# A change to a kernel

A Trainium2 kernel in raw Bass. Each change is traced through the code before it is run; then its result is given, and at the end why.

## The inputs

From the reference program:

~~~python
kernel_name = 'mk_cond_seq_d4_seqx_r4_57fb8c'
~~~

The reference program's inputs, by name, type and shape:

~~~text
x: float32 [2, 1024, 256]
cond_1024: float32 [2, 256]
L0_cond_Wm: float32 [256, 1536]
L0_cond_bm: float32 [1536]
L0_cond_Lam_re: float32 [64]
L0_cond_Lam_im: float32 [64]
L0_cond_B_re: float32 [64, 256]
L0_cond_B_im: float32 [64, 256]
L0_cond_C_re: float32 [256, 64]
L0_cond_C_im: float32 [256, 64]
L0_cond_D_diag: float32 [256]
L0_cond_log_step: float32 [64]
L0_cond_Wc: float32 [256, 512]
L0_cond_bc: float32 [512]
L0_cond_W1: float32 [256, 1024]
L0_cond_b1: float32 [1024]
L0_cond_W2: float32 [1024, 256]
L0_cond_b2: float32 [256]
L1_cond_norm1_w: float32 [256]
L1_cond_film1_w: float32 [256, 512]
L1_cond_film1_b: float32 [512]
L1_cond_q_w: float32 [256, 256]
L1_cond_q_b: float32 [256]
L1_cond_k_w: float32 [256, 256]
L1_cond_k_b: float32 [256]
L1_cond_v_w: float32 [256, 256]
L1_cond_v_b: float32 [256]
L1_cond_proj_w: float32 [256, 256]
L1_cond_proj_b: float32 [256]
L1_cond_norm2_w: float32 [256]
L1_cond_film2_w: float32 [256, 512]
L1_cond_film2_b: float32 [512]
L1_cond_mlp_w1: float32 [256, 1024]
L1_cond_mlp_b1: float32 [1024]
L1_cond_mlp_w2: float32 [1024, 256]
L1_cond_mlp_b2: float32 [256]
L2_cond_ln_g: float32 [256]
L2_cond_ln_b: float32 [256]
L2_cond_W1: float32 [256, 256]
L2_cond_b1: float32 [256]
L2_cond_W2: float32 [256, 8192]
L2_cond_b2: float32 [8192]
L3_cond_ln_g: float32 [256]
L3_cond_ln_b: float32 [256]
L3_cond_Wg: float32 [256, 256]
L3_cond_bg: float32 [256]
L3_cond_Wb: float32 [256, 256]
L3_cond_bb: float32 [256]
L3_cond_Wqkv: float32 [768, 256]
L3_cond_bqkv: float32 [768]
L3_cond_Wp: float32 [256, 256]
L3_cond_bp: float32 [256]
L3_cond_W1: float32 [1024, 256]
L3_cond_b1: float32 [1024]
L3_cond_W2: float32 [256, 1024]
L3_cond_b2: float32 [256]
~~~

## The kernel

This version passes the check below. Parts that the changes do not touch are left out, as marked.

~~~python
from contextlib import ExitStack
import numpy as np
import concourse.bass as bass
from concourse import mybir
F32 = mybir.dt.float32
BF16 = mybir.dt.bfloat16
F32R = mybir.dt.float32r
I32 = mybir.dt.int32
ALU = mybir.AluOpType
ACT = mybir.ActivationFunctionType
AX_X = mybir.AxisListType.X
P = 128
B, T, D = 2, 1024, 256
KB = D // P
NT = T // P
HALF = 512
NC = T // HALF
TPC = HALF // P
TWO = NT // 2
# ... lines 20 to 24 left out
NG = HEADS // GH
RANK = 8
LR = 4 * RANK * D
LCH = 1024
NLCH = LR // LCH
GCOL = 32
QTOK = T // (P // GCOL)
LG = LCH // (P // GCOL)
# ... lines 33 to 53 left out
NCB = 28
NCOND = NCB * P
LEVELS = T.bit_length() - 1
GROUPS = (("shift_a", "gamma"), ("shift_ff", "scale_c", "f1_scale", "f2_scale"))
PU, PM, P1, P2, P3 = range(0, 10, 2)
NPAR = 10
VC = dict(norm1=0, norm2=2, ln3_g=4, ln3_b=6, q_b=8, k_b=10, q3_b=12, k3_b=14, D=16, b1=18, mb1=26,
          lam_re=34, lam_im=35, log_step=36)
NVC = 37
BV, BP, MB2, BV3, BP3, B20 = range(6)
GA, GF, S3, B3 = range(4)
# ... lines 65 to 67 left out
def mlps(layer, turn, between, after):
    order, ups = [(turn, 0)], 0
    for d in range(B * NTILE):
        more = list(between.get(d, []))
        while ups < min(B * NTILE, d + 1 + LAG + max(0, 2 - d % NF if d else 0)):
            order += more[:1] + [(f"u{layer}", ups)]
            more = more[1:]
            if ups == NTILE - 1:
                order.append((turn, 1))
            ups += 1
        order += more + [(f"d{layer}", d)] + after.get(d, [])
    return order
# ... lines 80 to 89 stand in the diff
          ("att", 1), ("ws", 2), ("az", 1)]
SECOND = mlps(1, "n2", {0: [None, ("pr", 1), ("pn", 1)]},
# ... lines 92 to 95 left out
SCHED = [x for x in SCHED if x]
# ... lines 97 to 121 left out
SCHED += [(part, TWO + j) for j in range(TWO // NC, TWO) for part in ("p3a", "p3")] + [("st", NC + 1), ("end", 1), ("eh", NC + 1)]
def turned(b, stage):
# ... lines 124 to 130 stand in the diff
    return [("o", NT - 3), ("t", NT - 1)] if stage == "az" else [("o", NT - 2), ("o", NT - 1)]
def y0_tiles(stage):
    return range(TWO // NC) if stage == "ya" else range(TWO // NC, TWO)
def act_jobs(stage, b):
    if stage in ("n0", "m", "n1", "n2", "x2", "n3"):
        return turned(b, stage)
    if stage in ("ma", "mb"):
# ... lines 138 to 143 stand in the diff
    if stage in ("wt", "wv"):
# ... lines 145 to 147 left out
    if stage in ("att", "az", "ao"):
        jobs = []
# ... lines 150 to 162 left out
    if stage in ("a1", "a2"):
        return [(b, stage)]
    if stage == "f2":
        return [(b, "f2", j) for j in range(TWO)]
    return []
# ... lines 168 to 175 stand in the diff
    if stage == "p3a":
        return [(b // TWO, "p3", b % TWO)]
    if stage in ("hd", "hx"):
        return [(b, stage)]
    if stage in ("d0", "d1"):
# ... lines 181 to 183 left out
    return [(b, "y0", j) for j in y0_tiles(stage)] if stage in ("ya", "y0") else []
# ... lines 185 to 191 left out
def number(jobs_of):
    jobs = [j for stage, b in SCHED for j in jobs_of(stage, b)]
    return {j: n for n, j in enumerate(jobs)}
def order(*stages):
    return {x: n for n, x in enumerate(x for x in SCHED if x[0] in stages)}
# ... lines 197 to 203 stand in the diff
def build(nc, I, out):
    AJ, DJ, SJ, MJ = number(act_jobs), number(dve_jobs), number(split_jobs), number(max_jobs)
# ... lines 206 to 211 stand in the diff
            return ctx.enter_context(nc.sbuf_tensor(name, shape, dt))
        def sem(name):
            return ctx.enter_context(nc.semaphore(name))
        with ExitStack() as halves:
            def half(name, n):
                return halves.enter_context(nc.sbuf_tensor(name, [P, n], F32R))
# ... lines 218 to 221 left out
        with ExitStack() as rounded:
            def at(name, start, shape):
                n = int(np.prod(shape[1:]))
                with ExitStack() as room:
                    if start:
                        room.enter_context(nc.sbuf_tensor(f"BEFORE_{name}", [P, start], F32))
                    return room.enter_context(nc.sbuf_tensor(name, shape, F32R))
# ... lines 229 to 240 left out
        R = sb("R", [P, 20736])
        X = sb("X", [P, B, NT, D])
        XN = sb("XN", [P, B, NT, D])
# ... lines 244 to 248 left out
        BA = sb("BA", [P, 2, KB, P])
# ... lines 250 to 252 left out
        BC = sb("BC", [P, 6, D])
        GB = sb("GB", [P, B, 4, D])
        BG = sb("BG", [P, B, D])
        VEC = sb("VEC", [P, NVC])
        PAR = sb("PAR", [P, B, NPAR * KB])
        LA = sb("LA", [P, B, 2, KB, RANK])
        LB = sb("LB", [P, B, 2, D])
        ident = sb("ident", [P, P])
# ... lines 261 to 263 left out
        RST = sb("RST", [P, B, NT])
# ... lines 265 to 267 left out
        SM = sb("SM", [P, B, NT])
        RSM = sb("RSM", [P, B, NT])
        RVEC = sb("RVEC", [P, 1])
        SG = sb("SG", [P, 2])
        TM = sb("TM", [P, 28])
        TI = sb("TI", [P, 1], I32)
        CTX = sb("CTX", [P, KB, GCOL])
        ADC = sb("ADC", [P, KB, B])
        ADS = sb("ADS", [P, 10])
        COLB = sb("COLB", [P, NCB, B])
        NB = sb("NB", [P, B, NT])
# ... lines 279 to 289 left out
        WQF = WQ3[:, :, :, :].rearrange("p a k d -> p (a k d)")
# ... lines 291 to 297 left out
        ROWS = R[0:B, 8192:8192 + NCOND]
# ... lines 299 to 303 left out
        CTXB = WAF[:, 6 * D:6 * D + B * KB * P].rearrange("p (b k m) -> p b k m", b=B, k=KB)
# ... lines 305 to 311 stand in the diff
        WRAP = ANG[:, 2, 0, :]
        TRIG = ANG[:, 3]
        ZB = [[R[:, 8192 + (3 * b + i) * T:8192 + (3 * b + i + 1) * T] for i in range(3)] for b in range(B)]
        W2L = R[:, 16640:16640 + 4096].rearrange("p (s k n) -> p s k n", s=2, k=KB)
        LRO = WQF[:, 512:512 + 2 * LG].rearrange("p (s n) -> p s n", s=2)
# ... lines 317 to 338 left out
        PA = ctx.enter_context(nc.psum_tensor("PA", [P, 4, HALF], F32))
        PD = ctx.enter_context(nc.psum_tensor("PD", [P, 4, HALF], F32))
# ... lines 341 to 349 left out
        s_win = [sem("cond_weights_in0"), sem("cond_weights_in1"), sem("cond_weights_in2")]
        s_l1in = sem("adapter_first_weights_in")
        s_bin = sem("broadcast_rows_in")
# ... lines 353 to 361 left out
        s_ctxb = sem("cond_columns_repeated")
        s_rowf = sem("cond_rows_full")
        s_rowe = sem("cond_rows_copied")
        s_cbf = sem("bias_columns_full")
# ... lines 366 to 375 stand in the diff
        s_ada = sem("ada_rows_ready")
# ... lines 377 to 380 left out
        s_bx = sem("state_maps_ready")
        s_par = sem("params_ready")
# ... lines 383 to 388 left out
        s_lrst = [sem("adapter_rows_spread0"), sem("adapter_rows_spread1")]
        s_vp = sem("v_padding_ready")
        s_afull = sem("act_bank_full")
        s_aev = sem("act_bank_evacuated")
        s_aevd = sem("act_bank_evacuated_by_dve")
        s_dfull = sem("dve_bank_full")
        s_dev = sem("dve_bank_evacuated")
        s_dstep = sem("dve_step")
        s_gstep = sem("pool_step")
        s_stats = sem("stats_ready")
        s_rstd = sem("rstd_ready")
        s_xn = sem("xn_ready")
# ... lines 401 to 441 left out
        def evacuated(e, *job):
            by_dve, n = AE[AJ[job]]
            e.wait_ge((s_aev, s_aevd)[by_dve], n)
# ... lines 445 to 464 left out
        def run(engine_stages):
            for stage, b in SCHED:
                if stage in engine_stages:
                    engine_stages[stage](b)
        block = ctx.enter_context(nc.Block())
        @block.sync
        def _(sp):
# ... lines 472 to 494 left out
            sp.dma_start(CT[:, :, :], I["ct"]).then_inc(s_bin, 16)
            sp.dma_start(BC[:, :, :], I["bc"].partition_broadcast(P)).then_inc(s_bin, 16)
# ... lines 497 to 502 left out
            sp.dma_start(LN3.rearrange("p (s d) -> p s d", s=2), I["lnrow"][3:5].partition_broadcast(P)).then_inc(s_gin, 16)
# ... lines 504 to 510 stand in the diff
                    sp.dma_start(W12[:, 0].rearrange("p (k n) -> p k n", k=KB), kp(I["w1_0"])).then_inc(s_w1in[0], 16)
# ... lines 512 to 518 stand in the diff
                        if which < 2:
# ... lines 520 to 525 left out
                        sp.dma_start(dst, src).then_inc(s_lrst[i % 2], 16)
# ... lines 527 to 598 left out
        def _(po):
# ... lines 600 to 610 left out
            i.then_inc(s_ctxb, 1)
            cnt = [0]
            def link(i):
# ... lines 614 to 619 stand in the diff
                    t = slice(h * TPC, (h + 1) * TPC)
# ... lines 621 to 627 left out
                    po.tensor_tensor(RST[:, b, t], ve_, MHALF[:, t], ALU.pow).then_inc(s_rstd, 1)
# ... lines 629 to 633 left out
            def prebias_in_mlp(layer, row):
                def f(part):
                    b, i = divmod(part, NTILE)
                    c, f_ = divmod(i, NF)
                    if 2 <= f_ < 2 + TPC:
# ... lines 639 to 647 stand in the diff
                    link(po.tensor_tensor(RST[:, b, t], VE[:, b, t], MHALF[:, t], ALU.pow))
                    po.tensor_tensor(NB[:, b, t], NB[:, b, t], RST[:, b, t], ALU.mult).then_inc(s_rstd, 1)
            def ada_rstd(_):
                po.wait_ge(s_ada_st, 1)
# ... lines 652 to 660 stand in the diff
                    link(po.tensor_tensor(CTXB[:, b].rearrange("p k m -> p (k m)"), GB[:, b, S3, :], LN3[:, D:2 * D], ALU.mult))
                    po.tensor_tensor(GB[:, b, S3, :], GB[:, b, S3, :], LN3[:, 0:D], ALU.mult)
                    link(po.tensor_tensor(GB[:, b, B3, :], GB[:, b, B3, :], CTXB[:, b].rearrange("p k m -> p (k m)"), ALU.add))
                po.sem_inc(s_last, 1)
            def normed(stage, eps, rms=False):
                return lambda b: rstd(stage, b, eps, rms)
# ... lines 667 to 671 left out
            def bu(part):
# ... lines 673 to 712 left out
            def step(n):
# ... lines 714 to 725 stand in the diff
        @block.scalar
        def _(act):
            act.wait_ge(s_ang, 1)
            act.activation(TRIG, ARG, ACT.Sin).then_inc(s_trig, 1)
            def hidden_rows(i):
# ... lines 731 to 762 stand in the diff
                while AE[seen[0]][0]:
                    seen[0] += 1
                assert n == seen[0], (job, n, seen)
                seen[0] += 1
                act.wait_ge(s_afull, n + 1)
                return PA[:, n % 4, :]
            def full_bank(*job):
# ... lines 770 to 775 stand in the diff
                n = SJ[job]
# ... lines 777 to 779 left out
            def high_weights(n):
                layer, w = divmod(n, 2)
                if layer == 0:
                    act.wait_ge(s_dfull, DJ[(w, "y0", TWO - 1)] + 1)
# ... lines 784 to 786 left out
                act.activation(WH[layer][w], W12[:, w], ACT.Copy).then_inc(s_whigh, 1)
            def modulated_tile(stage, p, layer):
                def f(b):
                    if stage == "ma":
                        act.wait_ge(s_par, 2)
                    for job in act_jobs(stage, b):
                        q = p * KB + job[3]
                        dst = tile_to_split(layer, job)
                        act.activation(dst, bank(*job), ACT.Identity,
                                       bias=PAR[:, b, q + KB:q + KB + 1], scale=PAR[:, b, q:q + 1]).then_inc(s_aev, 1)
# ... lines 797 to 802 stand in the diff
                            act.activation(XT[:, b, k, h * HALF:(h + 1) * HALF], bank(b, stage, h, k), ACT.Identity,
                                           bias=PAR[:, b, q + KB:q + KB + 1], scale=PAR[:, b, q:q + 1]).then_inc(s_aev, 1)
                return f
            def copied(stage, dst, func=ACT.Copy):
                def f(b):
                    for h in range(NC):
                        for k in range(KB):
                            act.activation(dst(b)[:, k, h * HALF:(h + 1) * HALF], bank(b, stage, h, k), func).then_inc(s_aev, 1)
                return f
            def hidden(stage, func, bias, layer):
                def f(part):
                    for b, tag, c, f_ in act_jobs(stage, part):
                        dst = tile_to_split(layer, (b, tag, c, f_))
                        act.activation(dst, bank(b, tag, c, f_), func, bias=vec(bias, f_)).then_inc(s_aev, 1)
# ... lines 817 to 832 left out
                def f(b):
                    for kind, t in attention(stage):
                        if kind == "s":
                            probs(b, t)
                        elif kind == "t":
                            probs_turned(b, t)
# ... lines 839 to 846 left out
                def f(b):
                    act.activation(Y8[:, s, :], bank(b, tag)[:, 0:QTOK], ACT.Copy).then_inc(s_aev, 1)
# ... lines 849 to 853 left out
            def copy_heads_out(m):
# ... lines 855 to 857 left out
                act.activation(UOS[m % 2], PA[:, 3, :], ACT.Copy).then_inc(s_uo, 1)
            def step(n):
                m, kt = divmod(n, NT)
                if n == 0:
                    act.wait_ge(s_afull, AJ[(1, "f2", TWO - 1)] + 1)
                if n >= 2:
                    act.wait_ge(s_pv, n - 1)
                for j in range(GH):
# ... lines 866 to 868 left out
                    act.wait_ge(s_efull, e + 1)
# ... lines 870 to 876 stand in the diff
                 "qk": qk, "att": att("att"), "az": att("az"), "x2": copied("x2", lambda b: X2T[b]), "a1": rank_rows("a1", 0), "a2": rank_rows("a2", 1),
# ... lines 878 to 880 left out
        def _(pe):
            def row_columns(o, row):
# ... lines 883 to 900 stand in the diff
                return m
# ... lines 902 to 932 stand in the diff
                    row_columns(abank(0, "ad", 0), TR[1]).then_inc(s_afull, 1)
                elif i == 1:
# ... lines 935 to 939 left out
                    m.then_inc(s_afull, 1)
                else:
                    pe.wait_ge(s_gelu, 1)
# ... lines 943 to 949 stand in the diff
                seen[0] += 1
                if hold[kind]:
                    hold[kind]()
                    hold[kind] = None
                if n >= 4:
                    if kind == "a":
                        evacuated(pe, *AORDER[n - 4])
                    else:
                        pe.wait_ge(ev, n - 3)
                return ps[0:rows_, n % 4, :]
            def abank(*job, rows_=P):
                return bank("a", AJ, sa, PA, None, job, rows_)
            def dbank(*job, rows_=P):
                return bank("d", DJ, sd, PD, s_dev, job, rows_)
            def turn(stage, src, norm=None):
                def f(b):
                    for job in act_jobs(stage, b):
# ... lines 967 to 975 stand in the diff
                        for t in range(TPC):
                            m = pe.transpose(o[:, t * P:(t + 1) * P], src(b)[:, h * TPC + t, k * P:(k + 1) * P], ident[:, :])
                        m.then_inc(s_afull, 1)
# ... lines 979 to 984 left out
            def xt_ready(b, stage, h):
                evacuated(pe, b, stage, h, KB - 1)
# ... lines 987 to 1000 stand in the diff
            def y0(stage):
# ... lines 1002 to 1018 left out
                def f(part):
                    pe.wait_ge(s_wh, 2 * layer + 1)
                    for b, tag, c, f_ in act_jobs(stage, part):
                        pe.wait_ge(s_split, SJ[(b, src, c, KB - 1)] + 1)
                        o = abank(b, tag, c, f_)
                        terms = [(k, w, x) for k in range(KB) for w, x in TERMS]
                        for n, (k, w, x) in enumerate(terms):
                            m = pe.matmul(o, parts[w][:, k, f_ * P:(f_ + 1) * P], XS[:, c, x, k, :],
                                          start=(n == 0), stop=(n == len(terms) - 1))
                        m.then_inc(s_afull, 1)
# ... lines 1029 to 1123 left out
                def f(b):
                    if stage == "att" and b == 0:
                        pe.wait_ge(s_dev, sd[0])
                    for kind, x in attention(stage):
                        {"s": scores, "v": values, "t": probs_turn, "o": times_v1}[kind](b, x)
                    if stage == "az":
                        hold["d"] = lambda: pe.wait_ge(s_exp1, (b + 1) * NT)
                return f
            def down(tag, src, s, ready):
                def f(b):
                    if tag == "a1":
                        pe.wait_ge(s_lowrank, 1)
                    ready(b)
                    o = abank(b, tag)
                    for k in range(KB):
                        for j in range(P // GCOL):
                            m = pe.matmul(o[GCOL * j:GCOL * j + RANK, 0:QTOK], LA[:, b, s, k, :],
                                          src(b)[:, k, j * QTOK:(j + 1) * QTOK], start=(k == 0), stop=(k == KB - 1))
                    m.then_inc(s_afull, 1)
# ... lines 1143 to 1280 left out
            def p3_first(part):
                b, j = divmod(part, TWO)
                c = j // (TWO // NC)
                if b:
                    heads_out_stored(pe, (B * NG - 2) * NC + c)
                    pe.wait_ge(s_dev, DJ[(NUNIT - NC + c, "hx")] + 1)
# ... lines 1287 to 1290 left out
            def p3(part):
# ... lines 1292 to 1297 stand in the diff
                 "n2": turn("n2", lambda b: XN[:, b], "pr"), "u1": up("u1", 1, "n2"), "d1": mlp_down("w21", "h1", 1),
# ... lines 1299 to 1304 left out
        def _(ve):
            cnt = [0]
            def link(i):
                cnt[0] += 1
                i.then_inc(s_dstep, 1)
                ve.wait_ge(s_dstep, cnt[0])
# ... lines 1311 to 1317 left out
            def tm(n):
                return TM[:, n:n + 1]
            ROUND = 1.5 * 2.0 ** 23
            DT, LR_, TH, RR, A0, A1, A2 = 0, 1, 2, 3, 10, 11, 12
            def exp(o, x):
# ... lines 1323 to 1333 left out
                l0(ve.tensor_tensor(tm(o), tm(A2), TI[:, :].bitcast(F32), ALU.mult))
# ... lines 1335 to 1341 stand in the diff
            l0(ve.tensor_copy(ARG[:, 1, 0:1], tm(TH)))
# ... lines 1343 to 1355 left out
            def stats(b, ready, halves=range(NC)):
                for h in halves:
# ... lines 1358 to 1363 left out
                    i.then_inc(s_stats, 1)
            def normalise(stage, b, mean):
                for h in range(NC):
                    ve.wait_ge(s_rstd, NORM[(stage, b)] * NC + h + 1)
                    for t in range(h * TPC, (h + 1) * TPC):
                        if mean:
                            i = ve.tensor_scalar(XN[:, b, t, :], X[:, b, t, :], MV[:, b, t, 0:1], RST[:, b, t:t + 1],
                                                 ALU.subtract, ALU.mult)
# ... lines 1372 to 1385 stand in the diff
                return VEC[:, VC[name]:VC[name] + KB].unsqueeze(2).to_broadcast([P, KB, B])
# ... lines 1387 to 1403 stand in the diff
            l0(ve.tensor_tensor(tm(A3), tm(NR), lam_im, ALU.mult))
# ... lines 1405 to 1415 left out
            ve.tensor_scalar(BX[:, 2, :], BX[:, 1, :], tm(WW), None, ALU.mult)
# ... lines 1417 to 1423 stand in the diff
                cos, sin = TRIG[:, 0, i:i + 1], TRIG[:, 1, i:i + 1]
                ve.tensor_scalar(T1[:, a], S2[:, a], sin, None, ALU.mult)
                link(ve.tensor_scalar(T2[:, a], C2[:, a], sin, None, ALU.mult))
                ve.scalar_tensor_tensor(C2[:, q], C2[:, a], cos, T1[:, a], ALU.mult, ALU.subtract)
# ... lines 1428 to 1433 stand in the diff
                ve.tensor_tensor(gb, c("gamma"), v("ln3_b"), ALU.mult)
# ... lines 1435 to 1438 left out
                l0(ve.tensor_tensor(p(P3), c("gamma"), v("ln3_g"), ALU.mult))
# ... lines 1440 to 1442 left out
                ve.tensor_tensor(p(PM + 1), sc, c("shift_ff"), ALU.add).then_inc(s_par, 1)
            def gated_maps(b):
# ... lines 1445 to 1463 stand in the diff
                ve.bn_aggr(ADS[0:B, 6:8], ADS[0:B, 0:6]).then_inc(s_ada_st, 1)
            def ada_normalise(_):
# ... lines 1466 to 1469 left out
            def hidden_rows(i):
                if i == 0:
                    ve.tensor_copy(ADC[:, :, :].rearrange("p k b -> p (k b)"), bank_of(0, "ad", 0)[:, 0:KB * B]).then_inc(s_aevd, 1)
                elif i == 1:
                    ve.tensor_tensor(TR[2], bank_of(0, "ad", 1)[0:B, 0:D], LNR[2], ALU.add).then_inc(s_aevd, 1)
# ... lines 1475 to 1478 left out
                    ve.tensor_copy(HIDC[:, :, 0:B], bank_of(0, "ad", 2)[:, 0:KB * B].rearrange("p (k b) -> p k b", b=B)
                                   ).then_inc(s_aevd, 1)
            sd = [0]
            def bank(*job, rows_=P):
                n = DJ[job]
                assert n == sd[0], (job, n, sd)
                sd[0] += 1
                ve.wait_ge(s_dfull, n + 1)
                return PD[0:rows_, n % 4, :]
# ... lines 1488 to 1493 left out
            def add_bank(b, tag, j, pre=None):
                if pre:
                    ve.wait_ge(s_pre, PRE[pre] * NC + j // 2 + 1)
                x = X[:, b, two(j), :]
# ... lines 1498 to 1507 stand in the diff
                ve.wait_ge(s_lbin, 32)
# ... lines 1509 to 1512 left out
            def bu(part):
# ... lines 1514 to 1518 left out
                ve.tensor_tensor(T1, bank(b, "bu", c, 0), C2[:, q], ALU.mult).then_inc(s_dev, 1)
                ve.tensor_tensor(T2, bank(b, "bu", c, 1), S2[:, q], ALU.mult).then_inc(s_dev, 1)
# ... lines 1521 to 1527 left out
                def f(b):
                    for j in y0_tiles(stage):
                        add_bank(b, "y0", j)
                    ve.wait_ge(s_dev, sd[0])
                    stats(b, lambda h: None, [int(stage == "y0")])
# ... lines 1533 to 1573 left out
            def bank_of(*job):
                n = AJ[job]
                ve.wait_ge(s_afull, n + 1)
                return PA[:, n % 4, :]
            def wt(b):
                ve.tensor_copy(WVT.rearrange("p k n -> p (k n)"), bank_of(b, "wt", 0)).then_inc(s_aevd, 1)
                ve.wait_ge(s_zs, B * NC)
                ve.tensor_copy(VBC.rearrange("p k m -> p (k m)"), bank_of(b, "wt", 1)[:, 0:KB * P]).then_inc(s_aevd, 1)
            def wv(b):
                ve.tensor_copy(WA[:, 2].rearrange("p k d -> p (k d)"), bank_of(b, "wv", 0)).then_inc(s_aevd, 1)
                row = BC[:, BP, :]
                ve.wait_ge(s_bin, 32)
                ve.tensor_tensor(row, bank_of(b, "wv", 1)[:, 0:D], row, ALU.add).then_inc(s_aevd, 1)
# ... lines 1587 to 1620 left out
                def f(b):
                    for kind, x in attention(stage):
                        {"s": scores_max, "v": values, "t": probs_low, "o": weighted_values}[kind](b, x)
# ... lines 1624 to 1706 left out
            def end_half(part):
                b, h = divmod(part, NC)
                tiles = range(h * TPC, (h + 1) * TPC)
                ve.wait_ge(s_stats, NORM[("end", b)] * NC + h + 1)
# ... lines 1711 to 1716 left out
                ve.wait_ge(s_rstd, NORM[("end", b)] * NC + h + 1)
                for t in tiles:
# ... lines 1719 to 1726 stand in the diff
                 "f2": f2, "fn": lambda b: normalise("f2", b, True), "qk3": qk3, "v3": v3, "mx": reduce_max,
# ... lines 1728 to 1779 left out
~~~

## The check

Each version is built for the chip and then run in the instruction-level simulator with its race detector on. The run must end, and the outputs must be finite and agree with the reference within bounds. A version can fail by a data race, a semaphore race, a deadlock, NaN or inf, wrong values, a read of memory that it has not written, or a refusal by the build. The simulator fills memory that was never written with NaN and refuses most reads of bytes that still belong to an earlier tile. The race detector takes semaphore waits and drains, with what follows from them, as order. Queue order serves between TensorE's matmuls and transposes, except in the row-tile case below; on another engine it does not order a compute instruction's write after an earlier compute instruction's read, whatever the distance. It also counts as data races, when nothing orders them, two engines on one PSUM bank and 32-partition quadrant, reads included; two matmuls from different row tiles of one tiling mode into one bank and quadrant; and two Pool instructions in which different Q7 cores both read or both write the same 16 partitions, the cores being counted from each operand's start partition. A wait on an engine's compute instruction covers its earlier compute instructions. Most reads of SBUF or PSUM bytes last written under another tensor's name are refused, padding included.

## Change 1, to the kernel above

~~~diff
--- before.py
+++ after.py
@@ -80,10 +80,12 @@
 def weave(*lists):
     return [x for n in range(max(map(len, lists))) for one in lists for x in one[n:n + 1]]
 assert NLCH == 8 and TWO == P // GCOL
-SCHED = [("nn", 0), ("n0", 0), ("bu", 0), ("cg", 0), ("sx", 1), ("nn", 1), ("bu", 1), ("as", 0), ("ya", 0), ("n0", 1), ("an", 0),
-         ("bu", 2), ("ad", 0), ("y0", 0), ("cg", 1), ("ad", 1), ("bu", 3), ("ws", 0), ("ad", 2), ("gb", 0), ("lr", 0), ("yn", 0),
-         ("lr", 1), ("ya", 1), ("ma", 0), ("lr", 2), ("y0", 1), ("mb", 0), ("lr", 3), ("lr", 4)]
-FIRST = mlps(0, "m", {0: [None, ("ws", 1), ("lr", 5), ("lr", 6), ("lr", 7), ("yn", 1)]},
+SCHED = [("nn", 0), ("gg", 0), ("n0", 0), ("ba", 0), ("cg", 0), ("bu", 0), ("as", 0), ("sx", 1), ("nn", 1), ("an", 0), ("bu", 1),
+         ("ad", 0), ("gr", 0), ("gg", 1), ("ya", 0), ("ad", 1), ("n0", 1), ("gc", 0), ("bu", 2), ("ad", 2), ("y0", 0), ("cg", 1),
+         ("lr", 0), ("bu", 3), ("ws", 0), ("bg", 0), ("yn", 0), ("yn", 1), ("lr", 1), ("ma", 0), ("ya", 1), ("lr", 2), ("y0", 1),
+         ("mb", 0)]
+FIRST = mlps(0, "m", {0: [None, ("ws", 1), ("yn", 2)], 1: [("yn", 3)], 2: [("gk", 0)], 4: [("gk", 1)], 5: [("lr", 3)],
+                      6: [("gb", 0)], 8: [("lr", 4)], 11: [("lr", 5)], 13: [("lr", 6)], 16: [("lr", 7)]},
              {NTILE - 1: [("h0", 0)], B * NTILE - 6: [("wt", 0)], B * NTILE - 4: [("wv", 0)]})
 SCHED += FIRST[1:] + [("h0", 1)]
 SCHED += [("n1", 0), ("qk", 0), ("lb", 0), ("att", 0), ("az", 0), ("n1", 1), ("ao", 0), ("qk", 1), ("pr", 0), ("pn", 0),
@@ -124,7 +126,7 @@
     return [(b, stage, h, k) for h in range(NC) for k in range(KB)]
 def attention(stage):
     if stage == "att":
-        jobs = [("s", 0), ("s", 1)] + [("v", j) for j in range(TWO)]
+        jobs = [("v", 0), ("s", 0), ("s", 1)] + [("v", j) for j in range(1, TWO)]
         for t in range(NT - 1):
             jobs += [("t", t)] + [("s", t + 2)] * (t + 2 < NT) + [("o", t - 2)] * (t >= 2)
         return jobs
@@ -138,6 +140,8 @@
         return turned(b, "m")[:KB] if stage == "ma" else turned(b, "m")[KB:]
     if stage == "ad":
         return [(0, "ad", b)]
+    if stage in ("gg", "ba", "gr", "gc", "gk", "lr"):
+        return [(b, stage)]
     if stage in ("u0", "u1"):
         b, i = divmod(b, NTILE)
         return [(b, "h" + stage[1], i // NF, i % NF)]
@@ -168,8 +172,6 @@
 def split_jobs(stage, b):
     return act_jobs(stage, b) if stage in ("m", "ma", "mb", "n2", "u0", "u1") else []
 def dve_jobs(stage, b):
-    if stage == "lr":
-        return [(b, "lr")]
     if stage == "bu":
         b, c = divmod(b, NC)
         return [(b, "bu", c, s) for s in range(2)]
@@ -197,7 +199,7 @@
 def evacuations(jobs):
     seen, out = [0, 0], []
     for _, tag, *_ in jobs:
-        by_dve = int(tag in ("ad", "wt", "wv", "q", "k", "v1", "p", "o", "qk3", "v3", "f2"))
+        by_dve = int(tag in ("ad", "gc", "wt", "wv", "q", "k", "v1", "p", "o", "qk3", "v3", "f2"))
         seen[by_dve] += 1
         out.append((by_dve, seen[by_dve]))
     return out
@@ -206,6 +208,10 @@
     AE = evacuations(AJ)
     NORM = order("n0", "y0", "h0", "pr", "f2", "end")
     PRE = order("y0", "h0", "pr", "f2")
+    NORMED = order("h0", "pr", "f2")
+    halves_done = [("nn", b, h) for tag, b in SCHED if tag == "nn" for h in range(NC)]
+    halves_done += [("yn", *divmod(part, NC)) for tag, part in SCHED if tag == "yn"]
+    FIRSTN_HALF = {x: n + 1 for n, x in enumerate(halves_done)}
     ctx = ExitStack()
     with ctx:
         def sb(name, shape, dt=F32):
@@ -305,7 +311,7 @@
         BX = R[:, 14592:14592 + 4 * D].rearrange("p (s d) -> p s d", s=4)
         T1 = R[:, 15616:15616 + HALF]
         T2 = R[:, 16128:16128 + HALF]
-        GR = [T1, T2]
+        GR = [T1, R[:, 7680:7680 + HALF]]
         ANG = R[:, 7168:7168 + 4 * 2 * LEVELS].rearrange("p (a s n) -> p a s n", a=4, s=2)
         TURNS = ANG[:, 0, 0, :]
         ARG = ANG[:, 1]
@@ -366,10 +372,9 @@
         s_cbe = sem("bias_columns_copied")
         s_colf = sem("cond_columns_full")
         s_cole = sem("cond_columns_copied")
-        s_gbf = sem("gate_banks_full")
-        s_gbe = sem("gate_banks_copied")
-        s_baf = sem("state_map_bank_full")
-        s_bae = sem("state_map_copied")
+        s_rowin = sem("decay_exponents_ready")
+        s_decay = sem("decays_ready")
+        s_gates = sem("gate_rows_ready")
         s_xn0 = sem("first_xn_ready")
         s_ada_st = sem("ada_stats")
         s_ada_rs = sem("ada_rstd")
@@ -504,7 +509,7 @@
             for n in range(NLCH + 2):
                 if n < NLCH:
                     if n >= 2:
-                        sp.wait_ge(s_dfull, DJ[(n - 2, "lr")] + 1)
+                        sp.wait_ge(s_afull, AJ[(n - 2, "lr")] + 1)
                     cols = slice(n * LCH, (n + 1) * LCH)
                     sp.dma_start(W2L[:, n % 2], kp(I["l2_w2"])[:, :, cols]).then_inc(s_l2in[n % 2], 16)
                 if n == 1:
@@ -512,7 +517,7 @@
                     sp.dma_start(W12[:, 1].rearrange("p (f d) -> p f d", f=NF), kp(I["w2_0"])).then_inc(s_w2in[0], 16)
                 if n >= 2:
                     i = n - 2
-                    sp.wait_ge(s_dev, DJ[(i, "lr")] + 1)
+                    evacuated(sp, i, "lr")
                     which, part = divmod(i * LCH, RANK * D)
                     for b in range(B):
                         src = LRO[b:P:GCOL, i % 2, :]
@@ -614,6 +619,22 @@
                 cnt[0] += 1
                 i.then_inc(s_gstep, 1)
                 po.wait_ge(s_gstep, cnt[0])
+            def tm(n):
+                return TM[:, n:n + 1]
+            E0, E1, E2, ROUND = 8, 9, 13, 1.5 * 2.0 ** 23
+            po.wait_ge(s_rowin, 1)
+            link(po.tensor_scalar(tm(E0), tm(1), -87.0, 88.0, ALU.max, ALU.min))
+            link(po.tensor_scalar(tm(E1), tm(E0), 1.4426950408889634, ROUND, ALU.mult, ALU.add))
+            link(po.tensor_scalar(tm(E1), tm(E1), -ROUND, None, ALU.add))
+            link(po.tensor_scalar(tm(E0), tm(E1), -0.693359375, tm(E0), ALU.mult, ALU.add))
+            link(po.tensor_scalar(tm(E0), tm(E1), 2.12194440e-4, tm(E0), ALU.mult, ALU.add))
+            link(po.tensor_scalar(tm(E2), tm(E0), 1 / 5040, 1 / 720, ALU.mult, ALU.add))
+            for q in (1 / 120, 1 / 24, 1 / 6, 0.5, 1.0, 1.0):
+                link(po.tensor_scalar(tm(E2), tm(E2), tm(E0), q, ALU.mult, ALU.add))
+            link(po.tensor_scalar(tm(E1), tm(E1), 127.0, 2.0 ** 23, ALU.add, ALU.mult))
+            link(po.tensor_copy(TI[:, :], tm(E1)))
+            link(po.tensor_tensor(RVEC[:, :], tm(E2), TI[:, :].bitcast(F32), ALU.mult))
+            po.sem_inc(s_decay, 1)
             def rstd(stage, b, eps, rms=False):
                 for h in range(NC):
                     po.wait_ge(s_stats, NORM[(stage, b)] * NC + h + 1)
@@ -639,9 +660,9 @@
                         po.wait_ge(s_split, SJ[(b, f"h{layer}", c, f_)] + 1)
                         prebias(b, c * TPC + f_ - 2, row(b))
                 return f
-            def first_rstd(b):
+            def first_rstd(stage, b):
                 for h in range(NC):
-                    po.wait_ge(s_stats, NORM[("n0", b)] * NC + h + 1)
+                    po.wait_ge(s_stats, NORM[(stage, b)] * NC + h + 1)
                     t = slice(h * TPC, (h + 1) * TPC)
                     po.tensor_scalar(NB[:, b, t], MV[:, b, t, 0], -1.0, None, ALU.mult)
                     link(po.tensor_scalar(VE[:, b, t], MV[:, b, t, 1], 1e-5, None, ALU.add))
@@ -652,9 +673,15 @@
                 po.tensor_scalar(ADS[0:B, 8:9], ADS[0:B, 7:8], 1e-5, None, ALU.add).then_inc(s_ada_rs, 1)
                 po.wait_ge(s_ada_rs, 1)
                 po.tensor_tensor(ADS[0:B, 9:10], ADS[0:B, 8:9], MHALF[0:B, 0:1], ALU.pow).then_inc(s_ada_rs, 1)
+            def gated_bias(_):
+                po.wait_ge(s_gates, B)
+                po.wait_ge(s_bin, 32)
+                for b in range(B):
+                    i = po.tensor_tensor(BG[:, b, :], BC[:, B20, :], GB[:, b, GF, :], ALU.mult)
+                link(i)
             def last_norm_rows(_):
                 po.wait_ge(s_gin, 64)
-                po.wait_ge(s_gbe, 2 * B)
+                evacuated(po, 1, "gk")
                 for b in range(B):
                     both = GB[:, b, 2:4, :].rearrange("p s d -> p (s d)")
                     link(po.tensor_tensor(both, both, BROW[:, 2 * D:4 * D], ALU.add))
@@ -714,12 +741,12 @@
                 m, kt = divmod(n, NT)
                 if n == 0:
                     for b in range(B):
-                        po.wait_ge(s_xn, (PRE[("f2", b)] + 1) * NC)
+                        po.wait_ge(s_xn, (NORMED[("f2", b)] + 1) * NC)
                         for t in range(NT):
                             prebias(b, t, BC[:, BP3, :])
                 if kt == 0 and 1 <= m < NUNIT - 1:
                     heads_out(m - 1)
-            run({"nn": first_rstd, "as": ada_rstd, "gb": last_norm_rows, "bu": bu, "y0": normed("y0", 1e-5),
+            run({"nn": lambda b: first_rstd("n0", b), "bg": gated_bias, "as": ada_rstd, "gb": last_norm_rows, "bu": bu, "y0": lambda b: first_rstd("y0", b),
                  "d0": prebias_in_mlp(0, lambda b: BG[:, b, :]), "h0": normed("h0", 1e-6, rms=True), "att": att,
                  "pr": normed("pr", 1e-6, rms=True), "d1": prebias_in_mlp(1, lambda b: BC[:, MB2, :]), "x2": x2,
                  "f2": normed("f2", 1e-5), "qk3": qk3, "step": step, "end": normed("end", 1e-5)})
@@ -731,32 +758,8 @@
                 if i == 1:
                     act.wait_ge(s_hid, 1)
                     act.activation(TR[3], TR[2], ACT.Gelu).then_inc(s_gelu, 1)
-            def cond_rows(g_):
-                n = GCOL * len(GROUPS[g_])
-                act.wait_ge(s_rowf, g_ + 1)
-                act.activation(GR[g_][0:n], PD[0:n, g_, :], ACT.Copy).then_inc(s_rowe, 1)
             act.wait_ge(s_cbf, 1)
-            act.activation(COLB[:, :, :].rearrange("p n b -> p (n b)"), PA[:, 3, 0:NCB * B], ACT.Copy).then_inc(s_cbe, 1)
-            cond_rows(0)
-            def gate_bank(i):
-                act.wait_ge(s_gbf, i + 1)
-                u, b = divmod(i, B)
-                act.activation(GB[:, b, 2 * u:2 * u + 2, :].rearrange("p s d -> p (s d)"), PD[:, (2 + b, b)[u], :], ACT.Copy
-                               ).then_inc(s_gbe, 1)
-            def first_normalise(b):
-                for h in range(NC):
-                    act.wait_ge(s_rstd, NORM[("n0", b)] * NC + h + 1)
-                    for t in range(h * TPC, (h + 1) * TPC):
-                        i = act.activation(XN[:, b, t, :], X[:, b, t, :], ACT.Identity, bias=NB[:, b, t:t + 1],
-                                           scale=RST[:, b, t:t + 1])
-                    i.then_inc(s_xn0, 1)
-                if b == 0:
-                    cond_rows(1)
-                    for n in range(2 * B):
-                        gate_bank(n)
-                    act.wait_ge(s_baf, 1)
-                    act.activation(BA[:, :, :, :].rearrange("p s k n -> p (s k n)"), PA[:, 2, :], ACT.Copy).then_inc(s_bae, 1)
-                    act.wait_ge(s_par, 1)
+            act.activation(COLB[:, :, :].rearrange("p n b -> p (n b)"), PD[:, 2, 0:NCB * B], ACT.Copy).then_inc(s_cbe, 1)
             seen = [0]
             def bank(*job):
                 n = AJ[job]
@@ -770,6 +773,35 @@
                 n = AJ[job]
                 act.wait_ge(s_afull, n + 1)
                 return PA[:, n % 4, :]
+            def half_normalised(b, h):
+                for t in range(h * TPC, (h + 1) * TPC):
+                    i = act.activation(XN[:, b, t, :], X[:, b, t, :], ACT.Identity, bias=NB[:, b, t:t + 1],
+                                       scale=RST[:, b, t:t + 1])
+                i.then_inc(s_xn0, 1)
+            def first_normalise(b):
+                for h in range(NC):
+                    act.wait_ge(s_rstd, NORM[("n0", b)] * NC + h + 1)
+                    half_normalised(b, h)
+                    if b == 0 and h == 0:
+                        n = GCOL * len(GROUPS[0])
+                        act.wait_ge(s_rowf, 1)
+                        act.activation(GR[0][0:n], PD[0:n, 0, :], ACT.Copy).then_inc(s_rowe, 1)
+            def second_normalise(part):
+                b, h = divmod(part, NC)
+                act.wait_ge(s_rstd, NORM[("y0", b)] * NC + h + 1)
+                half_normalised(b, h)
+            def gate_rows(tag, u):
+                def f(b):
+                    act.activation(GB[:, b, u:u + 2, :].rearrange("p s d -> p (s d)"), bank(b, tag), ACT.Copy).then_inc(s_aev, 1)
+                return f
+            def grouped_rows(b):
+                act.activation(GR[1], bank(b, "gr"), ACT.Copy).then_inc(s_aev, 1)
+            def state_maps(b):
+                act.activation(BA[:, :, :, :].rearrange("p s k n -> p (s k n)"), bank(b, "ba"), ACT.Copy).then_inc(s_aev, 1)
+            def lr(n):
+                if n >= 2:
+                    act.wait_ge(s_lrst[n % 2], 16 * B * (n // 2))
+                act.activation(LRO[:, n % 2, :], bank(n, "lr")[:, 0:LG], ACT.Copy).then_inc(s_aev, 1)
             def vec(name, k=0):
                 return VEC[:, VC[name] + k:VC[name] + k + 1]
             def tile_to_split(layer, job):
@@ -797,6 +829,8 @@
                 return f
             def modulated(stage, p):
                 def f(b):
+                    if stage == "n0" and b == 0:
+                        act.wait_ge(s_par, 1)
                     for h in range(NC):
                         for k in range(KB):
                             q = p * KB + k
@@ -870,7 +904,8 @@
                     act.activation(PB[:, n % 2, j, :], PA[:, e % NEB, :], ACT.Exp).then_inc(s_exp3, 1)
                 if n == NSTEP - 1:
                     copy_heads_out(NUNIT - 1)
-            run({"ws": high_weights, "nn": first_normalise, "ad": hidden_rows, "n0": modulated("n0", PU),
+            run({"ws": high_weights, "nn": first_normalise, "yn": second_normalise, "gg": gate_rows("gg", 0),
+                 "gk": gate_rows("gk", 2), "gr": grouped_rows, "ba": state_maps, "lr": lr, "ad": hidden_rows, "n0": modulated("n0", PU),
                  "ma": modulated_tile("ma", PM, 0), "mb": modulated_tile("mb", PM, 0), "m": modulated_tile("m", PM, 0), "n1": modulated("n1", P1),
                  "n2": modulated_tile("n2", P2, 1), "n3": modulated("n3", P3),
                  "u0": hidden("u0", ACT.Gelu_apprx_tanh, "b1", 0), "u1": hidden("u1", ACT.Gelu, "mb1", 1),
@@ -883,18 +918,17 @@
                 for k in range(KB):
                     m = pe.transpose(o[:, k * B:(k + 1) * B], row[:, k * P:(k + 1) * P], ident[0:B, 0:B])
                 return m
-            def cond_rows(g_):
+            def cond_rows(o, g_):
                 for k in range(KB):
                     for j, name in enumerate(GROUPS[g_]):
-                        m = pe.matmul(PD[GCOL * j:GCOL * (j + 1), g_, :], CTX[:, k, :],
+                        m = pe.matmul(o[GCOL * j:GCOL * (j + 1), :], CTX[:, k, :],
                                       WC[:, k, CW[name] * P:CW[name] * P + HALF], start=(k == 0), stop=(k == KB - 1))
-                m.then_inc(s_rowf, 1)
-            def cond_columns(g_):
-                pe.wait_ge(s_rowe, g_ + 1)
+                return m
+            def cond_columns(o, g_):
                 n = GCOL * len(GROUPS[g_])
                 for i in range(HALF // P):
-                    m = pe.transpose(PA[:, g_, i * n:(i + 1) * n], GR[g_][0:n, i * P:(i + 1) * P], ident[0:n, 0:n])
-                m.then_inc(s_colf, 1)
+                    m = pe.transpose(o[:, i * n:(i + 1) * n], GR[g_][0:n, i * P:(i + 1) * P], ident[0:n, 0:n])
+                return m
             def repeated_row(o, b, name, n):
                 for k in range(KB):
                     m = pe.matmul(o, CTXB[:, b, k, :], WC[:, k, CW[name] * P:CW[name] * P + n], start=(k == 0), stop=(k == KB - 1))
@@ -902,31 +936,38 @@
             pe.wait_ge(s_const, 3)
             pe.wait_ge(s_rin, 16)
             for n in range(NCB):
-                m = pe.transpose(PA[:, 3, n * B:(n + 1) * B], ROWS[:, n * P:(n + 1) * P], ident[0:B, 0:B])
+                m = pe.transpose(PD[:, 2, n * B:(n + 1) * B], ROWS[:, n * P:(n + 1) * P], ident[0:B, 0:B])
             m.then_inc(s_cbf, 1)
             pe.wait_ge(s_tin, 16)
             pe.wait_ge(s_win[0], 32)
-            cond_rows(0)
-            cond_columns(0)
-            pe.wait_ge(s_win[1], 16)
-            pe.wait_ge(s_win[2], 16)
-            cond_rows(1)
-            pe.wait_ge(s_ctxb, 1)
-            for b in range(B):
-                repeated_row(PD[:, 2 + b, 0:D], b, "gate_a", D)
-                repeated_row(PD[:, 2 + b, D:2 * D], b, "gate_ff", D).then_inc(s_gbf, 1)
-            cond_columns(1)
-            for b in range(B):
-                repeated_row(PD[:, b, :], b, "gamma", HALF).then_inc(s_gbf, 1)
-            pe.wait_ge(s_bx, 1)
-            for s in range(2):
-                for k in range(KB):
-                    m = pe.transpose(PA[:, 2, (2 * s + k) * P:(2 * s + k + 1) * P], BX[:, 2 + s, k * P:(k + 1) * P], ident[:, :])
-            m.then_inc(s_baf, 1)
-            def a_banks_free():
-                pe.wait_ge(s_cole, 2)
-                pe.wait_ge(s_bae, 1)
+            cond_rows(PD[:, 0, :], 0).then_inc(s_rowf, 1)
+            pe.wait_ge(s_rowe, 1)
+            cond_columns(PD[:, 3, :], 0).then_inc(s_colf, 1)
+            def d_banks_free():
+                pe.wait_ge(s_cole, 1)
                 pe.wait_ge(s_cbe, 1)
+            def gates(b):
+                if b == 0:
+                    pe.wait_ge(s_ctxb, 1)
+                    pe.wait_ge(s_win[1], 16)
+                o = abank(b, "gg")
+                repeated_row(o[:, 0:D], b, "gate_a", D)
+                repeated_row(o[:, D:2 * D], b, "gate_ff", D).then_inc(s_afull, 1)
+            def last_rows(b):
+                repeated_row(abank(b, "gk"), b, "gamma", HALF).then_inc(s_afull, 1)
+            def state_maps(b):
+                pe.wait_ge(s_bx, 1)
+                o = abank(b, "ba")
+                for s in range(2):
+                    for k in range(KB):
+                        m = pe.transpose(o[:, (2 * s + k) * P:(2 * s + k + 1) * P], BX[:, 2 + s, k * P:(k + 1) * P], ident[:, :])
+                m.then_inc(s_afull, 1)
+            def grouped_rows(b):
+                pe.wait_ge(s_win[2], 16)
+                cond_rows(abank(b, "gr"), 1).then_inc(s_afull, 1)
+            def grouped_columns(b):
+                evacuated(pe, b, "gr")
+                cond_columns(abank(b, "gc"), 1).then_inc(s_afull, 1)
             def hidden_rows(i):
                 if i == 0:
                     pe.wait_ge(s_ada, 1)
@@ -943,7 +984,7 @@
                     row_columns(abank(0, "ad", 2), TR[3]).then_inc(s_afull, 1)
             sa, sd = [0], [0]
             AORDER = list(AJ)
-            hold = {"a": a_banks_free, "d": lambda: pe.wait_ge(s_gbe, 2 * B)}
+            hold = {"a": None, "d": d_banks_free}
             def bank(kind, jobs, seen, ps, ev, job, rows_):
                 n = jobs[job]
                 assert n == seen[0], (job, n, seen)
@@ -967,9 +1008,11 @@
                         h, k = job[2:]
                         if k == 0:
                             if norm == "n0":
-                                pe.wait_ge(s_xn0, b * NC + h + 1)
+                                pe.wait_ge(s_xn0, FIRSTN_HALF[("nn", b, h)])
+                            elif norm == "y0":
+                                pe.wait_ge(s_xn0, FIRSTN_HALF[("yn", b, h)])
                             elif norm:
-                                pe.wait_ge(s_xn, PRE[(norm, b)] * NC + h + 1)
+                                pe.wait_ge(s_xn, NORMED[(norm, b)] * NC + h + 1)
                             elif stage == "x2":
                                 pe.wait_ge(s_dev, DJ[(b, "w21", (h + 1) * TPC - 1)] + 1)
                         o = abank(*job)
@@ -987,14 +1030,16 @@
             def lr(n):
                 evacuated(pe, 0, "ad", 2)
                 pe.wait_ge(s_l2in[n % 2], 16 * (n // 2 + 1))
-                o = dbank(n, "lr")
+                o = abank(n, "lr")
                 for k in range(KB):
                     for j in range(P // GCOL):
                         m = pe.matmul(o[GCOL * j:GCOL * (j + 1), 0:LG], HIDC[:, k, :],
                                       W2L[:, n % 2, k, j * LG:(j + 1) * LG], start=(k == 0), stop=(k == KB - 1))
-                m.then_inc(s_dfull, 1)
+                m.then_inc(s_afull, 1)
             def bu(part):
                 b, c = divmod(part, NC)
+                if part == 0:
+                    evacuated(pe, 0, "ba")
                 xt_ready(b, "n0", c)
                 for s in range(2):
                     project(dbank(b, "bu", c, s), BA[:, s], 0, b, c, s_dfull)
@@ -1292,6 +1337,7 @@
                 b, j = divmod(part, TWO)
                 p3_half(held[-1], b, j, 1).then_inc(s_dfull, 1)
             run({"n0": turn("n0", lambda b: XN[:, b], "n0"), "ad": hidden_rows, "lr": lr, "bu": bu, "ya": y0("ya"), "y0": y0("y0"),
+                 "gg": gates, "gk": last_rows, "ba": state_maps, "gr": grouped_rows, "gc": grouped_columns,
                  "ma": turn("ma", lambda b: XN[:, b], "y0"), "mb": turn("mb", lambda b: XN[:, b], "y0"),
                  "m": turn("m", lambda b: XN[:, b], "y0"), "u0": up("u0", 0, "m"), "d0": mlp_down("w20", "h0", 0),
                  "n1": turn("n1", lambda b: XN[:, b], "h0"), "wt": wt, "wv": wv, "qk": qk, "att": att("att"), "az": att("az"), "ao": att("ao"),
@@ -1335,7 +1381,7 @@
             lam_re, lam_im = (VEC[:, VC[n]:VC[n] + 1] for n in ("lam_re", "lam_im"))
             l0(ve.tensor_copy(tm(LR_), VEC[:, VC["log_step"]:VC["log_step"] + 1]))
             exp(DT, LR_)
-            ve.tensor_tensor(tm(LR_), lam_re, tm(DT), ALU.mult)
+            ve.tensor_tensor(tm(LR_), lam_re, tm(DT), ALU.mult).then_inc(s_rowin, 1)
             l0(ve.tensor_tensor(tm(TH), lam_im, tm(DT), ALU.mult))
             PI1, PI2, PI3 = 6.28125, 1.93500518798828125e-3, 3.0199159819e-7
             angle = ARG[:, 1, :]
@@ -1372,14 +1418,12 @@
                         else:
                             i = ve.tensor_scalar(XN[:, b, t, :], X[:, b, t, :], RST[:, b, t:t + 1], None, ALU.mult)
                     i.then_inc(s_xn, 1)
-            def cond_columns(g_):
-                ve.wait_ge(s_colf, g_ + 1)
-                turned_ = PA[:, g_, 0:HALF // P * GCOL * len(GROUPS[g_])].rearrange("p (i j c) -> p j i c", i=HALF // P, c=GCOL)
+            def cond_columns(o, g_):
+                turned_ = o[:, 0:HALF // P * GCOL * len(GROUPS[g_])].rearrange("p (i j c) -> p j i c", i=HALF // P, c=GCOL)
                 for j, name in enumerate(GROUPS[g_]):
                     q = slice(CW[name], CW[name] + HALF // P)
                     i = ve.tensor_tensor(COLR[:, q, :], turned_[:, j, :, 0:B], COLB[:, q, :], ALU.add)
-                i.then_inc(s_cole, 1)
-                ve.wait_ge(s_cole, g_ + 1)
+                return i
             def c(name):
                 return COLR[:, CW[name]:CW[name] + KB, :]
             def v(name):
@@ -1387,17 +1431,12 @@
             def p(n):
                 return PAR[:, :, n * KB:(n + 1) * KB].rearrange("p b k -> p k b")
             stats(0, lambda h: ve.wait_ge(s_xin[0][h], 16))
-            ve.wait_ge(s_cbe, 1)
-            cond_columns(0)
-            ve.tensor_scalar(p(PU), c("scale_a"), 1.0, None, ALU.add)
-            ve.tensor_copy(p(PU + 1), c("shift_a")).then_inc(s_par, 1)
-            exp(RR, LR_)
-            ve.tensor_copy(RVEC[:, :], tm(RR))
+            ve.wait_ge(s_decay, 1)
             ve.wait_ge(s_trig, 1)
             cos, sin = TRIG[:, 0, 0:1], TRIG[:, 1, 0:1]
             NR, NI, DEN, FR, FI, UU, WW, A3, A4 = 14, 15, 16, 17, 18, 4, 5, 6, 7
-            ve.tensor_scalar(tm(NR), cos, tm(RR), -1.0, ALU.mult, ALU.add)
-            ve.tensor_tensor(tm(NI), sin, tm(RR), ALU.mult)
+            ve.tensor_scalar(tm(NR), cos, RVEC[:, 0:1], -1.0, ALU.mult, ALU.add)
+            ve.tensor_tensor(tm(NI), sin, RVEC[:, 0:1], ALU.mult)
             l0(ve.tensor_tensor(tm(A4), lam_im, lam_im, ALU.mult))
             ve.scalar_tensor_tensor(tm(DEN), lam_re, lam_re, tm(A4), ALU.mult, ALU.add)
             ve.tensor_tensor(tm(A0), tm(NI), lam_im, ALU.mult)
@@ -1417,7 +1456,6 @@
             l0(ve.tensor_scalar(BX[:, 3, :], BX[:, 0, :], tm(WW), None, ALU.mult))
             ve.scalar_tensor_tensor(BX[:, 2, :], BX[:, 0, :], tm(UU), BX[:, 2, :], ALU.mult, ALU.add)
             ve.scalar_tensor_tensor(BX[:, 3, :], BX[:, 1, :], tm(UU), BX[:, 3, :], ALU.mult, ALU.subtract).then_inc(s_bx, 1)
-            cond_columns(1)
             def table_level(i):
                 n = 1 << i
                 a, q = slice(0, n), slice(n, 2 * n)
@@ -1428,6 +1466,17 @@
                 link(ve.scalar_tensor_tensor(S2[:, q], S2[:, a], cos, T2[:, a], ALU.mult, ALU.add))
             for i in range(LEVELS - 1):
                 table_level(i)
+                if i == 2:
+                    ve.wait_ge(s_cbe, 1)
+                    ve.wait_ge(s_colf, 1)
+                    link(cond_columns(PD[:, 3, :], 0))
+                    ve.sem_inc(s_cole, 1)
+                    ve.tensor_scalar(p(PU), c("scale_a"), 1.0, None, ALU.add)
+                    ve.tensor_copy(p(PU + 1), c("shift_a")).then_inc(s_par, 1)
+            def grouped_columns(b):
+                cond_columns(bank_of(b, "gc"), 1).then_inc(s_aevd, 1)
+                evacuated(ve, b, "gc")
+                params()
             def params():
                 sf, sc, gb = (TM[:, 16 + 4 * n:20 + 4 * n].rearrange("p (k b) -> p k b", k=KB) for n in range(3))
                 ve.tensor_scalar(sf, c("scale_ff"), 1.0, None, ALU.add)
@@ -1445,19 +1494,16 @@
                 if b == 0:
                     ve.wait_ge(s_bin, 32)
                     ve.wait_ge(s_gin, 64)
-                ve.wait_ge(s_gbe, B)
+                evacuated(ve, b, "gg")
                 gates = GB[:, b, 0:2, :].rearrange("p s d -> p (s d)")
                 link(ve.tensor_tensor(gates, gates, BROW[:, 0:2 * D], ALU.add))
+                ve.sem_inc(s_gates, 1)
                 for s in range(2):
                     ve.scalar_tensor_tensor(CG[:, b, s, :], CT[:, s, :], SG[:, s:s + 1], GB[:, b, GA, :], ALU.mult, ALU.mult)
                 for k in range(KB):
                     i = ve.scalar_tensor_tensor(DG[:, b, k, :], ident[:, :], VEC[:, VC["D"] + k:VC["D"] + k + 1],
                                                 GB[:, b, GA, k * P:(k + 1) * P], ALU.mult, ALU.mult)
                 i.then_inc(s_cg, 1)
-                if b:
-                    for a in range(B):
-                        ve.tensor_tensor(BG[:, a, :], BC[:, B20, :], GB[:, a, GF, :], ALU.mult)
-                    params()
             def ada_stats(_):
                 ve.wait_ge(s_ain, 48)
                 l0(ve.bn_stats(ADS[0:B, 0:6], TR[0]))
@@ -1498,10 +1544,6 @@
                 ve.tensor_tensor(x, pair(bank(b, tag, j)), x, ALU.add).then_inc(s_dev, 1)
             def first_stats(b):
                 stats(b, lambda h: ve.wait_ge(s_xin[b][h], 16))
-            def lr(n):
-                if n >= 2:
-                    ve.wait_ge(s_lrst[n % 2], 16 * B * (n // 2))
-                ve.tensor_copy(LRO[:, n % 2, :], bank(n, "lr")[:, 0:LG]).then_inc(s_dev, 1)
             def lb(_):
                 for u in range(2):
                     ve.wait_ge(s_lrst[u], 16 * B * NLCH // 2)
@@ -1719,8 +1761,8 @@
                     i = ve.scalar_tensor_tensor(XN[:, b, t, :], XN[:, b, t, :], RST[:, b, t:t + 1], X[:, b, t, :],
                                                 ALU.mult, ALU.add)
                 i.then_inc(s_fin, 1)
-            run({"ws": low_weights, "yn": lambda b: normalise("y0", b, True), "pn": lambda b: normalise("pr", b, False),
-                  "sx": first_stats, "cg": gated_maps, "as": ada_stats, "an": ada_normalise, "ad": hidden_rows, "lr": lr, "bu": bu,
+            run({"ws": low_weights, "pn": lambda b: normalise("pr", b, False),
+                  "sx": first_stats, "cg": gated_maps, "as": ada_stats, "an": ada_normalise, "ad": hidden_rows, "gc": grouped_columns, "bu": bu,
                  "ya": y0("ya"), "y0": y0("y0"), "ma": split("ma"), "mb": split("mb"), "m": split("m"), "n2": split("n2"), "u0": split("u0"),
                  "u1": split("u1"), "d0": d0, "h0": h0, "lb": lb, "wt": wt, "wv": wv, "qk": qk, "att": att("att"), "az": att("az"),
                  "ao": att("ao"), "pr": pr, "d1": d1,
~~~

### Trace

1. Hunks in order.
 - SCHED/FIRST: new stages gg, ba, gr, gc, gk; lr, yn, gb and bg move.
 - attention("att"): one v job goes first.
 - act_jobs gains gg, ba, gr, gc, gk, lr; dve_jobs loses lr; gc joins the DVE evacuations.
 - NORMED and FIRSTN_HALF: new orders for s_xn and s_xn0.
 - GR: `[T1, T2]` becomes `[T1, R[:, 7680:7680 + HALF]]`.
 - Semaphores: s_gbf, s_gbe, s_baf, s_bae go; s_rowin, s_decay, s_gates come.
 - SP: lr waits move to s_afull and evacuated.
 - Pool: exp on TM columns 8, 9, 13, TI, RVEC; first_rstd for y0; gated_bias.
 - ACT: COLB from PD bank 2; the GR[0] copy inside first_normalise; yn, gate rows, BA and LRO copies.
 - PE: preamble on PD banks 0, 2, 3; the other preamble products through abank.
 - DVE: the cond_columns(0) wait moves after table_level(2); params moves into gc; BG leaves cg.

2. Pool exponent. DVE writes `tm(LR_)` (column 1) with `.then_inc(s_rowin, 1)`; Pool does `po.wait_ge(s_rowin, 1)`. Each Pool step is linked on s_gstep, so in-place uses such as `tm(E0), tm(E1), -0.693359375, tm(E0)` follow completed writes. TI was last read by DVE in exp(DT), before s_rowin. RVEC is written with a link, then `po.sem_inc(s_decay, 1)`, and DVE waits `s_decay` before reading `RVEC[:, 0:1]`. Printed DVE columns are 0-7, 10-12 and 14-18, then 16-27 in params, so 8, 9 and 13 are apart from those. Left-out angle lines could use them, and no verdict rests on that. All operands are SBUF, which Pool may use.

3. Does the preamble hang? DVE runs stats(0) and waits s_decay, which Pool gives after s_rowin; s_trig is given by ACT's first activation. ACT's GR[0] copy waits s_rstd for half 0 (Pool, after s_stats from stats(0)) and s_rowf (PE). PE waits s_rowe, then gives s_colf; DVE waits s_colf after table_level(2). No cycle appears. ACT's n0 waits s_par 1, given right after that; ba needs s_bx, given earlier. This closes.

4. PD banks. COLB uses bank 2, rows bank 0, columns bank 3. The first dbank calls `d_banks_free`: s_cole 1 (so s_colf and s_rowe are past) and s_cbe 1. Bank 0 was read before s_rowe, bank 2 before s_cbe, bank 3 before s_cole. `link(cond_columns(...))` waits for completion before `ve.sem_inc(s_cole, 1)`. This holds.

5. GR[1] moves off T2. ANG has 4*2*LEVELS = 80 columns, 7168 to 7247; GR[1] is 7680 to 8191; ROWS starts at 8192. No printed overlap. The move matters because table levels write T2 while gr runs later.

6. GR[0] is still T1, R columns 15616 to 16127. The accesses:
 - ACT writes partitions 0-63, all 512 columns: `act.activation(GR[0][0:n], PD[0:n, 0, :], ACT.Copy).then_inc(s_rowe, 1)` with n = 32*2 = 64.
 - PE reads it in `cond_columns(PD[:, 3, :], 0).then_inc(s_colf, 1)`.
 - DVE writes it in every table level: `ve.tensor_scalar(T1[:, a], S2[:, a], sin, None, ALU.mult)`.
 Question: is the DVE write behind the PE read? Trip i = 0 writes column 0, i = 1 columns 0-1, i = 2 columns 0-3, on all partitions. Only after trip 2 does `if i == 2:` reach `ve.wait_ge(s_colf, 1)`. Trips 3 to 8 are ordered; trips 0 to 2 are not ordered by that wait.

7. Could another wait order trips 0-2? Before them DVE's printed waits are s_xin, s_decay and s_trig. s_decay comes from Pool before its first rstd, so it carries nothing about ACT's copy. s_trig comes from ACT's first instruction, ahead of the copy. The removed lines `ve.wait_ge(s_cbe, 1)` and `cond_columns(0)` stood before the BX work and held s_colf; nothing replaces them ahead of table_level(0). Lines 1405-1415 are left out and lie in the BX computation; a wait for the B input may be there, but nothing printed would make it carry s_rowe or s_colf.

8. Could the order run the other way, the table before ACT's copy? ACT's copy waits s_rstd half 0 and s_rowf. Those depend on stats(0), inputs and PE row products, not on table_level. So DVE's T1 writes and reads for levels 0-2 are unordered with ACT's write and PE's read of the same partitions 0-63, columns 0-3. Either the table reads back ACT's rows or the transposes take table products. The Trainium skill's overview page says that engines run in parallel and synchronize only through semaphores, so this is a data race.

9. Remaining places. yn on ACT: m's turn waits FIRSTN_HALF, which counts nn and yn halves in schedule order, matching ACT's increments. s_xn loses y0, and both printed consumers use NORMED. Pool's prebias of X in d0 waits s_split of h0 tiles, which follow m tiles, which follow the ACT reads of X for that half.

10. lr through PA: SP waits s_afull before refilling W2L and `evacuated(sp, i, "lr")` before sending LRO; ACT waits s_lrst before reuse. gg: cg waits `evacuated(ve, b, "gg")`, and gated_bias waits s_gates 2, each given after a link. gc: `evacuated(ve, b, "gc")` precedes params. gk: gb waits its evacuation. Whether CTXB and WC survive until gk at d 2 and 4 depends on left-out lines, so nothing is concluded there.

11. Weighing. The printed fault is steps 6 to 8: the table's first three levels write T1 before the only wait that covers GR[0]'s use, with no order from any printed semaphore. The race detector sees this whatever the timing, early in the run, ahead of any comparison of values. The forecast is a data race on T1.

Verdict before the run: it fails with a data race (chance of passing: 10 in 100).

### Result

The version failed with a data race.

~~~text
RaceCondition: Single-core race (core 0)
WRITE(R) without proper synchronization with prior op WRITE(R) which is Activation instruction #7, but this WRITE is only synchronized with Activation instructions through #1.
Prior Instruction I-982 : ACT Activation wait:S[cond_rows_full]>=1 out=[dt.float32@R_set+15616:[[20736, 64], [1, 512]]] in=[dt.float32@PD_set:[[2048, 64], [1, 512]], 0, 1, 0] func=ActivationFunctionType.Copy  update:S[cond_rows_copied]++1
Current Instruction I-8598 : DVE TensorScalarPtr out=[dt.float32@R_set+15616:[[20736, 128], [1, 1]]] in=[dt.float32@S2_set:[[1024, 128], [1, 1]], dt.float32@R_set+7238:[[20736, 128], [1, 1]]] op0=AluOpType.mult reverse0=False op1=AluOpType.bypass reverse1=False apply_transpose=False is_tensor_scalar_addr=False is_scalar_tensor_tensor=False is_tensor_tensor_scan=False negate_second_output=False 
~~~

## Trying a fix

Steps 6 to 8 found this. I-982 is ACT's copy into `GR[0]` (R+15616, 64 partitions); I-8598 is `table_level(0)` writing `T1`, synchronized only through Activation #1. The wait on `s_colf` must precede the loop, covering copy and transposes.

~~~diff
--- before.py
+++ after.py
@@ -1465,9 +1465,9 @@
                 ve.scalar_tensor_tensor(C2[:, q], C2[:, a], cos, T1[:, a], ALU.mult, ALU.subtract)
                 link(ve.scalar_tensor_tensor(S2[:, q], S2[:, a], cos, T2[:, a], ALU.mult, ALU.add))
+            ve.wait_ge(s_colf, 1)
             for i in range(LEVELS - 1):
                 table_level(i)
                 if i == 2:
                     ve.wait_ge(s_cbe, 1)
-                    ve.wait_ge(s_colf, 1)
                     link(cond_columns(PD[:, 3, :], 0))
                     ve.sem_inc(s_cole, 1)
~~~

PE gives `s_colf` after its transposes read `GR[0]`, and it issued them after `s_rowe`, so the early wait orders every `T1` write behind both accesses. It adds no cycle: PE and ACT need only inputs, `stats(0)` and Pool's rstd, all ahead of the table, and `s_bx` is already given. No count or space changes. The main risk is a second fault hidden by the first, chiefly `gk` reading `CTXB` and `WC` late, where left-out lines decide. Chance of passing: 77 in 100.

The patched version failed with a data race.

~~~text
RaceCondition: Single-core race (core 0)
WRITE(HSR) without proper synchronization with prior op READ(R) which is PE instruction #285, but this WRITE is only synchronized with PE instructions through #272.
Prior Instruction I-3158 :  PE Matmult wait:S[act_bank_evacuated]>=23 out=[dt.float32@PA_set+1024:[[2048, 128], [1, 512]]] in=[dt.float32@R_set+3072:[[20736, 128], [1, 512]], dt.float32@WA_set+1536:[[2048, 128], [1, 128]]] start_tensor_calc=True stop_tensor_calc=False tile_size=(128, 128) tile_position=(0, 0) 
Current Instruction I-8883 : DVE TensorCopy wait:S[act_bank_evacuated]>=26 out=[dt.float32r@HSR_set+3072:[[8192, 128], [1, 512]]] in=[dt.float32@R_set+15104:[[20736, 128], [1, 512]]]  update:S[dve_step]++1
~~~

### A second try, on top of the first

The `T1` race no longer shows, and a second fault that it hid now does. PE #285 waits for 23 evacuations and reads R+3072 beside WA+1536, where `CTXB` starts, into a whole bank: the `gamma` product of `gk`. DVE's rounding copy writes HSR+3072, a tensor that shares R's bytes, ordered only through PE #272. `2: [("gk", 0)]` puts that read behind the first `u0` tiles; DVE's 26 evacuations likely end at the last of them, so its wait covers nothing of `gk`. `4: [("gk", 1)]` has the same slip. Both products must precede the MLP. Before `("gr", 0)` is best: `cond_rows` 0 has read the `gamma` weights, `("gg", 0)` has waited for `s_ctxb`, and waits for `gr` or `("gg", 1)` cover them. Waits before DVE's copies would touch left-out lines.

~~~diff
--- before.py
+++ after.py
@@ -82,8 +82,8 @@
 assert NLCH == 8 and TWO == P // GCOL
 SCHED = [("nn", 0), ("gg", 0), ("n0", 0), ("ba", 0), ("cg", 0), ("bu", 0), ("as", 0), ("sx", 1), ("nn", 1), ("an", 0), ("bu", 1),
-         ("ad", 0), ("gr", 0), ("gg", 1), ("ya", 0), ("ad", 1), ("n0", 1), ("gc", 0), ("bu", 2), ("ad", 2), ("y0", 0), ("cg", 1),
+         ("ad", 0), ("gk", 0), ("gk", 1), ("gr", 0), ("gg", 1), ("ya", 0), ("ad", 1), ("n0", 1), ("gc", 0), ("bu", 2), ("ad", 2), ("y0", 0), ("cg", 1),
          ("lr", 0), ("bu", 3), ("ws", 0), ("bg", 0), ("yn", 0), ("yn", 1), ("lr", 1), ("ma", 0), ("ya", 1), ("lr", 2), ("y0", 1),
          ("mb", 0)]
-FIRST = mlps(0, "m", {0: [None, ("ws", 1), ("yn", 2)], 1: [("yn", 3)], 2: [("gk", 0)], 4: [("gk", 1)], 5: [("lr", 3)],
+FIRST = mlps(0, "m", {0: [None, ("ws", 1), ("yn", 2)], 1: [("yn", 3)], 5: [("lr", 3)],
                       6: [("gb", 0)], 8: [("lr", 4)], 11: [("lr", 5)], 13: [("lr", 6)], 16: [("lr", 7)]},
              {NTILE - 1: [("h0", 0)], B * NTILE - 6: [("wt", 0)], B * NTILE - 4: [("wv", 0)]})
~~~

Every `u0` tile now follows both `gamma` products in PE order, so DVE's wait on its evacuation covers those reads. The number of bank jobs is unchanged and `AJ` and `AE` renumber them on all engines. Pool's later scratch use of `CTXB` stays behind `("gg", 1)`, because `gated_bias` waits for `s_gates`. The remaining risk is another hidden overlap, such as the late `lr` stages on `W2L` and `LRO`, whose neighbours are left out. Chance of passing: 69 in 100.

The patched version passed the check.

The pass confirms that no third fault stops the check; the patched version was not run on a chip. It cures both faults. It gives up the overlap of table levels 0 to 2 with `GR[0]`'s use, and the late place of `gk`. Moving `GR[0]` off `T1` is another place. "PE and ACT need only inputs" leaves out `act.wait_ge(s_ang, 1)`, which DVE serves before the table, and `pe.wait_ge(s_const, 3)`, whose increments stand in left-out lines. That `HSR` shares R's bytes rests on left-out lines and the message.

## Why change 1 failed

The rule is the overview page's: unsynced access by two engines to the same memory is a hazard, and only a semaphore orders them. In the passing kernel DVE's `cond_columns(0)`, with its `s_colf` wait, stood before the table and protected `T1`. A chip is exposed as well, since the page calls unsynced concurrent access a real hazard; the damage depends on timing (not run).

The second fault breaks the same rule under two names: a read must be ordered before another tensor overwrites its bytes. Of PE's own instructions, a wait on a PE product covers only that product and what PE issued before it. In the passing kernel the `gamma` products stood in PE's preamble, ahead of every stage of the schedule, so the MLP's waits covered them.

The trace in hindsight. Steps 6 to 8 decided the first race, with the right lines and the right cause. One false item: step 1 says "lr, yn, gb and bg move", but `("bg", 0)` is absent from the old schedule and is a new stage. Step 7 left open whether a wait in the omitted BX lines could carry `s_rowe`; the message settles that, giving ACT order only through instruction 1. Step 10's doubt over `CTXB` and `WC` surviving until `gk` rested on left-out lines. The run of the first try, which got past the table race, bore that doubt out for the weights in R, and the patched version passed with both `gk` stages moved earlier. It shows nothing against `CTXB`.

To carry over. When a wait is moved later past code that reuses a scratch buffer, check every earlier write of that buffer's aliases for another wait covering the old reader and writer, here `T1` under the name `GR[0]`. When a read is moved later in a schedule, check the same for every tensor laid over its operands, here the `gamma` weights that `gk` reads.
